# Rebalanced schedule for the first two blocks: attention pair types and PSUM banks, Q stacking engine, FFN weight-split slots, late gate/up scale, and a split first gate/up product

A Trainium2 kernel in raw Bass, reviewed for correctness before it was run.

## The reference

~~~python
import numpy as np
import jax
import jax.numpy as jnp
def _softmax(x, axis=-1):
    return jax.nn.softmax(x, axis=axis)
def _gelu(x):
    return jax.nn.gelu(x, approximate=True)
def _silu(x):
    return jax.nn.silu(x)
def _sigmoid(x):
    return jax.nn.sigmoid(x)
def _layernorm(x, axis=-1, eps=1e-05):
    m = jnp.mean(x, axis=axis, keepdims=True)
    v = jnp.var(x, axis=axis, keepdims=True)
    return (x - m) / jnp.sqrt(v + eps)
def _scatter_add(tgt, idx, src, axis=0):
    return tgt.at[idx].add(src)
def _segment_sum(src, seg, n):
    return jax.ops.segment_sum(src, seg, n)
kernel_name = 'mk_lm_tower_d1_tok_ids2048_r4_0e961c'
def setup_inputs(seed: int=0):
    np.random.seed(seed)
    _w = jnp.asarray
    def _rec_inputs():
        import jax
        import jax.numpy as jnp
        _rk = jax.random.key(seed)
        x = jax.random.randint(jax.random.fold_in(_rk, 1), (2, 1024), 0, 128, jnp.int32)
        return x
    x = _rec_inputs()
    def _L0_tok_setup():
        import jax, jax.numpy as jnp
        import numpy as np
        VOCAB = 128
        D_VIS = 512
        D_TXT = 512
        EPS = 1e-06
        VOCAB_OFFSET = 0
        def rms_norm(x, weight, eps):
            xf = x.astype(jnp.float32)
            var = jnp.mean(xf * xf, axis=-1, keepdims=True)
            normed = xf * jax.lax.rsqrt(var + eps)
            if weight is not None:
                normed = normed * weight.astype(jnp.float32)
            return normed.astype(x.dtype)
        key = jax.random.key(seed)
        k_ids, k_emb, k_w, k_proj = jax.random.split(key, 4)
        input_ids = jax.random.randint(k_ids, (8, 1024), 0, VOCAB, dtype=jnp.int64)
        emb_table = jax.random.normal(k_emb, (VOCAB, D_VIS), dtype=jnp.float32) * 0.02
        norm_weight = jnp.ones((D_VIS,), dtype=jnp.float32) + 0.01 * jax.random.normal(k_w, (D_VIS,), dtype=jnp.float32)
        proj_weight = jax.random.normal(k_proj, (D_TXT, D_VIS), dtype=jnp.float32) * 0.02
        return {'input_ids': input_ids, 'emb_table': emb_table, 'norm_weight': norm_weight, 'proj_weight': proj_weight}
    _L0_tok_all = _L0_tok_setup()
    _L0_tok_in = {k: v for k, v in _L0_tok_all.items() if k in ('emb_table', 'norm_weight', 'proj_weight')}
    del _L0_tok_all
    def _L0_attn_setup():
        import math
        import jax, jax.numpy as jnp
        import numpy as np
        B, T, D = (2, 512, 512)
        NH, NKV = (32, 8)
        HD = D // NH
        key = jax.random.key(seed)
        kx, kq, kk, kv, ko = jax.random.split(key, 5)
        s = 1.0 / math.sqrt(D)
        return {'x': jax.random.normal(kx, (B, T, D), dtype=jnp.float32), 'wq': jax.random.normal(kq, (D, NH * HD), dtype=jnp.float32) * s, 'wk': jax.random.normal(kk, (D, NKV * HD), dtype=jnp.float32) * s, 'wv': jax.random.normal(kv, (D, NKV * HD), dtype=jnp.float32) * s, 'wo': jax.random.normal(ko, (NH * HD, D), dtype=jnp.float32) * s}
    _L0_attn_all = _L0_attn_setup()
    _L0_attn_in = {k: v for k, v in _L0_attn_all.items() if k in ('wq', 'wk', 'wv', 'wo')}
    del _L0_attn_all
    def _L0_ffn_setup():
        import jax, jax.numpy as jnp
        import numpy as np
        DIM_IN = 512
        DIM_HIDDEN = 2048
        key = jax.random.key(seed)
        k_x, k_g, k_u, k_d = jax.random.split(key, 4)
        s_in = 1.0 / np.sqrt(DIM_IN)
        s_hid = 1.0 / np.sqrt(DIM_HIDDEN)
        x = jax.random.normal(k_x, (4, 512, DIM_IN), dtype=jnp.float32)
        w_gate = jax.random.uniform(k_g, (DIM_HIDDEN, DIM_IN), jnp.float32, -s_in, s_in)
        w_up = jax.random.uniform(k_u, (DIM_HIDDEN, DIM_IN), jnp.float32, -s_in, s_in)
        w_down = jax.random.uniform(k_d, (DIM_IN, DIM_HIDDEN), jnp.float32, -s_hid, s_hid)
        return {'x': x, 'w_gate': w_gate, 'w_up': w_up, 'w_down': w_down}
    _L0_ffn_all = _L0_ffn_setup()
    _L0_ffn_in = {k: v for k, v in _L0_ffn_all.items() if k in ('w_gate', 'w_up', 'w_down')}
    del _L0_ffn_all
    return {'x': x, 'L0_tok_emb_table': _L0_tok_in['emb_table'], 'L0_tok_norm_weight': _L0_tok_in['norm_weight'], 'L0_tok_proj_weight': _L0_tok_in['proj_weight'], 'L0_attn_wq': _L0_attn_in['wq'], 'L0_attn_wk': _L0_attn_in['wk'], 'L0_attn_wv': _L0_attn_in['wv'], 'L0_attn_wo': _L0_attn_in['wo'], 'L0_ffn_w_gate': _L0_ffn_in['w_gate'], 'L0_ffn_w_up': _L0_ffn_in['w_up'], 'L0_ffn_w_down': _L0_ffn_in['w_down']}
def reference(x, L0_tok_emb_table, L0_tok_norm_weight, L0_tok_proj_weight, L0_attn_wq, L0_attn_wk, L0_attn_wv, L0_attn_wo, L0_ffn_w_gate, L0_ffn_w_up, L0_ffn_w_down):
    import jax
    import jax.numpy as jnp
    def _L0_tok_ref(input_ids, emb_table, norm_weight, proj_weight):
        import jax, jax.numpy as jnp
        import numpy as np
        VOCAB = 128
        D_VIS = 512
        D_TXT = 512
        EPS = 1e-06
        VOCAB_OFFSET = 0
        def rms_norm(x, weight, eps):
            xf = x.astype(jnp.float32)
            var = jnp.mean(xf * xf, axis=-1, keepdims=True)
            normed = xf * jax.lax.rsqrt(var + eps)
            if weight is not None:
                normed = normed * weight.astype(jnp.float32)
            return normed.astype(x.dtype)
        hard_emb = emb_table[input_ids - VOCAB_OFFSET]
        hard_emb_norm = rms_norm(hard_emb, norm_weight, EPS)
        proj = jnp.einsum('bsd,ed->bse', hard_emb_norm, proj_weight)
        return rms_norm(proj, None, EPS)
    def _L0_attn_ref(x, wq, wk, wv, wo):
        import math
        import jax, jax.numpy as jnp
        import numpy as np
        B, T, D = (2, 512, 512)
        NH, NKV = (32, 8)
        HD = D // NH
        bsz, seqlen, _ = x.shape
        q = (x @ wq).reshape(bsz, seqlen, NH, HD).transpose(0, 2, 1, 3)
        k = (x @ wk).reshape(bsz, seqlen, NKV, HD).transpose(0, 2, 1, 3)
        v = (x @ wv).reshape(bsz, seqlen, NKV, HD).transpose(0, 2, 1, 3)
        rep = NH // NKV
        k = jnp.repeat(k, rep, axis=1)
        v = jnp.repeat(v, rep, axis=1)
        att = jnp.einsum('bhqd,bhkd->bhqk', q.astype(jnp.float32), k.astype(jnp.float32)) / math.sqrt(HD)
        mask = jnp.triu(jnp.ones((seqlen, seqlen), dtype=bool), k=1)
        att = jnp.where(mask[None, None, :, :], -jnp.inf, att)
        att = jax.nn.softmax(att, axis=-1)
        y = jnp.einsum('bhqk,bhkd->bhqd', att, v.astype(jnp.float32)).astype(q.dtype)
        y = y.transpose(0, 2, 1, 3).reshape(bsz, seqlen, NH * HD)
        return y @ wo
    def _L0_ffn_ref(x, w_gate, w_up, w_down):
        import jax, jax.numpy as jnp
        import numpy as np
        DIM_IN = 512
        DIM_HIDDEN = 2048
        gate = jnp.einsum('bsd,hd->bsh', x, w_gate)
        up = jnp.einsum('bsd,hd->bsh', x, w_up)
        gated = jax.nn.silu(gate) * up
        return jnp.einsum('bsh,dh->bsd', gated, w_down)
    h = _L0_tok_ref(x, L0_tok_emb_table, L0_tok_norm_weight, L0_tok_proj_weight)
    h = h + _L0_attn_ref(_layernorm(h, axis=-1), L0_attn_wq, L0_attn_wk, L0_attn_wv, L0_attn_wo)
    h = h + _L0_ffn_ref(_layernorm(h, axis=-1), L0_ffn_w_gate, L0_ffn_w_up, L0_ffn_w_down)
    return h
_drawn_inputs = setup_inputs
def setup_inputs(seed=0):
    import zlib
    import numpy as np
    out = dict(_drawn_inputs(seed))
    spreads = {}
    factors = {}
    for name, (base, spread) in spreads.items():
        noise = np.random.default_rng([zlib.crc32(name.encode()), seed]).standard_normal(out[name].shape)
        drawn = base * np.exp(spread * noise) if base else spread * noise
        out[name] = jnp.asarray(drawn.astype(out[name].dtype))
    for name, factor in factors.items():
        out[name] = (out[name] * factor).astype(out[name].dtype)
    return out
~~~

## The kernel before

This version passed the check below.

Parts that the change does not touch are left out, as marked.

~~~python
import concourse.bass as bass
from concourse import mybir
from contextlib import ExitStack
ALU = mybir.AluOpType
ACT = mybir.ActivationFunctionType
AX = mybir.AxisListType
F32 = mybir.dt.float32
F16 = mybir.dt.float16
BF16 = mybir.dt.bfloat16
I32 = mybir.dt.int32
U32 = mybir.dt.uint32
P = 128
B, SEQ, VOCAB, D = 2, 1024, 128, 512
HEADS, KV, HD = 32, 8, 16
HID = 2048
TOK = B * SEQ
DC = D // P
HC = HID // P
TILES = TOK // P
BLK = 256
TPB = BLK // P
BLOCKS = TOK // BLK
REP = HEADS // KV
UPT = KV
UPB = UPT * TPB
GW = REP * P
PVW = 2 * HD + 1
SLOTS = HC + 4 * TPB
CH = 1024
NCH = 24
SHIFT = 3 * CH
STK = 64
MROW = 48
RING = 3
VFW = HD + 1
HALF_PAIRS = (9, 11, 12, 13, 14, 15)
TAIL_PAIRS = (9,)
DVE_STACK = UPB + 6
EARLY = 8
EPS_RMS, EPS_LN = 1e-6, 1e-5
NEG = -3.0e38
X_UP = 2.0 ** 11
C_UP = 32.0
QKV_UP = 512.0
ONE_K = 2.0 ** 14
SEEN_MAX = 1.5
TINY = 1e-30
FIRST_SLOTS = dict(yt=(11, 18), wo=(13, 19), h1=(16, 20), ln=(17, 20), rs=(19, 20), xhat=(19, 20), xn=(20, 21), xl=(21, 21), fetch=(17, 20), m=(22, 3))
SECOND_SLOTS = dict(yt=(15, 20), wo=(16, 21), h1=(17, 21), ln=(17, 21), rs=(17, 21), xhat=(17, 21), xn=(19, 23), xl=(19, 23), fetch=(18, 22), m=(22, 3))
LATER_SLOTS = dict(yt=(13, 20), wo=(14, 21), h1=(15, 21), ln=(15, 21), rs=(16, 21), xhat=(16, 21), xn=(18, 23), xl=(18, 23), fetch=(18, 22), m=(22, 3))
HI_FIRST = {3: 0, 6: 1, 8: 2, 10: 3, 13: 4, 17: 5, 21: 6, 22: 7}
LOW_FIRST = {4: (0,), 7: (1,), 9: (2,), 11: (3,), 13: (4,), 21: (5,), 22: (6,), 23: (7,)}
HI_NEXT = dict(zip((0, 1, 3, 5, 7, 8, 10, 11, 13, 14, 15, 16, 17, 18, 19, 20), range(EARLY, NCH)))
FILL = {14: 2, 15: 2, 20: 8, 21: 5}
SECOND_MAX_SLOT = 4
WARM = 8
COUNT_ORDER = (0, 2, 1, 3)
WO_SCALE_SLOT = 0
WO_HIGH_SLOTS = (1, 2)
LEAD_FILL = 10
GU_FILL = {0: 16, 1: 14, 2: 10, 3: 9, **{s: 1 for s in range(4, 12)}}
GU_GRAM = {s: (32 + 8 * s, 40 + 8 * s) for s in range(4, 12)}
GU_DIAG_SLOT, GU_SUM_SLOT = 12, 13
WO_LOW_SLOTS = (5, 10)
GROUP_SLOTS = range(3, 6)
GRAM = {17: (0, 18), 18: (18, 34), 19: (34, 64)}
DN_BOUND_SLOT, DN_SUM_SLOT, DN_MAX_SLOT, DN_SCALE_SLOT = 20, 21, 22, 3
GU_SCALE_SLOT = 13
PIECES = ((0, 5), (5, 10), (10, 14), (14, 16))
RSQRT_MAGIC = float(0x5F3759DF - (1 << 22) - (1 << 31))
NEWTON = 3
def lm_block(nc, x_col, embT, emb, nw, projT, wqkv, wo, ffn_w, out, tok_tab, l_tab0, l_tab1, g_tab0, g_tab1):
    ctx = ExitStack()
    with ctx:
        def sb(name, width, dt):
            return ctx.enter_context(nc.sbuf_tensor(name, [P, width], dt))
        def sem(name):
            return ctx.enter_context(nc.semaphore(name))
        wbuf = sb("ffn_weights", 2 * NCH * CH + SHIFT, F16)
        gated = sb("gated_split", 2 * HC * BLK, F16)
        gth, gtl = (gated[:, i * HC * BLK:(i + 1) * HC * BLK].rearrange("p (j n) -> p j n", j=HC) for i in (0, 1))
# ... lines 82 to 84 left out
        xTh, xTl = ([act[:, b * 2048 + i * 1024:b * 2048 + (i + 1) * 1024].rearrange("p (c n) -> p c n", c=DC)
                     for b in (0, 1)] for i in (0, 1))
        h1 = [act[:, 4096 + i * 1024:4096 + (i + 1) * 1024].bitcast(F32) for i in range(4)]
        QG = [sb(f"token_rows{i}", 3072, F16) for i in range(TPB)]
        h0g = [QG[k][:, 2048:3072].bitcast(F32) for k in range(TPB)]
        Qst = sb("q_stack", RING * 256, F16)
        E = [sb(f"weights{i}", GW, F32) for i in range(RING)]
        WT = sb("weights_split", 2 * RING * GW, F16)
# ... lines 93 to 119 left out
        def half(i, h):
            return wbuf[:, i * 2 * CH + h * CH:i * 2 * CH + (h + 1) * CH]
        def gu_w(j, up, c, h):
            return half(j, h)[:, up * 512 + c * P:up * 512 + (c + 1) * P]
        def dn_w(j, h):
# ... lines 125 to 177 left out
        ps = ctx.enter_context(nc.psum_tensor("banks", [P, 8 * 512], F32))
# ... lines 179 to 184 left out
        def wo_bank(t):
            return b_S[0] if t == 1 else tail(t)
        def pv_bank(pair):
            if pair in TAIL_PAIRS:
                return b_tail
            return f_bank[1] if pair < UPB // 2 and pair % 2 == 1 else b_PV
        def wide(V):
            return V < 2 * UPB and V // 2 not in HALF_PAIRS
        def halves(V):
            return sum(not wide(u) for u in range(V))
        def lag(V):
            return 2 if wide(V) else 3
        def y_count(t):
            return t - TPB + 1
        def ev_slot(pair):
            return 2 * (pair % (UPB // 2)) + 1 + lag(2 * pair)
        x_in, emb_in, embT_in, nw_in, w_in, wo_in = (sem(n) for n in ("x_in", "emb_in", "embT_in", "nw_in", "wqkv_in", "wo_in"))
        proj_in = [sem(f"proj{i}_in") for i in range(DC)]
        ffn_in = [sem(f"ffn_pair{i}_in") for i in range(12)]
        consts, vstep = sem("consts"), sem("vector_step")
        tab = {n: sem("tab_" + n) for n in (
            "onehot", "counts", "counts_ev", "ssq", "pmean", "projc", "eT", "p", "pcT", "pcT_ev", "kv", "qm", "cols",
            "h0", "kh", "vh", "kl", "vl", "qh", "qlow", "zeroed", "ones", "qkv_sq", "qkv_sum", "wo_sq", "wo_sum", "scaled",
            "wo_hi", "wo_lo", "nseen", "diag",
            "key", "perm", "seen_mm", "index", "kn", "kn_ev", "kb", "kb_ev", "kb_ev_act", "qT", "qT_ev", "s_tab", "scan", "groups",
            "filler", "onsum", "vf", "gu_gram", "gu_diag", "gu_sum", "gu_scaled", "gstep", "gram", "dn_diag", "dn_sum", "dn_max", "dn_scaled")}
        tok_out, g_out = sem("token_table_written"), [sem(f"group_table{b}_written") for b in range(2)]
        l_out = [[sem(f"local_table{b}_{i}_written") for i in range(4)] for b in range(2)]
        split_hi, split_lo = sem("split_hi"), sem("split_lo")
        rows_in, mL_in, mG_in = ([sem(f"{n}{k}_in") for k in range(TPB)] for n in ("token_rows", "local_max", "group_max"))
        m_rdy, mstep = sem("m_ready"), sem("m_step")
        q_tr, q_st, scores, exp_done, w_rdy = (sem(n) for n in ("q_transposed", "q_stacked", "scores_ready", "exp_done", "w_ready"))
        wt_hi, wt_lo, pv_rdy, pv_ev = (sem(n) for n in ("wt_hi", "wt_lo", "pv_ready", "pv_evacuated"))
        rd_rdy, num_rdy, y_rdy = sem("rden_ready"), sem("num_ready"), sem("y_ready")
        yt_rdy, yt_hi, yt_lo = sem("yT_ready"), sem("yT_hi"), sem("yT_lo")
        wo_rdy, h1_rdy, xn_rdy = sem("wo_ready"), sem("h1_ready"), sem("xn_ready")
        xt_rdy, xt_hi, xt_lo = sem("xT_ready"), sem("xT_hi"), sem("xT_lo")
        gu_rdy, th_rdy, a_rdy, g2_rdy = sem("gu_ready"), sem("tanh_ready"), sem("act_gate_ready"), sem("gated_ready")
        gt_hi, gt_lo = sem("gated_hi"), sem("gated_lo")
        dn_rdy, fin_rdy = sem("down_ready"), sem("out_ready")
        stored = [sem("stored0"), sem("stored1")]
        def col(i, n=1):
# ... lines 227 to 232 left out
        POWQ, POWV, POWWO, POWG, POWD = 40, 42, 43, 44, 47
# ... lines 234 to 237 left out
        def _(sp):
# ... lines 239 to 252 left out
            def write_groups(b):
                g_dram = (g_tab0, g_tab1)[b].rearrange("(x j) h -> x (j h)", x=P)
                sp.wait_ge(tab["groups"], b + 1)
                sp.dma_start(g_dram, gpre[b]).then_inc(g_out[b], 16)
            sp.dma_start(t_wo, wo).then_inc(wo_in, 16)
            for i in range(4):
                load_pair(i)
# ... lines 260 to 265 left out
            write_local(1)
            sp.wait_ge(tab["wo_sq"], 1 + EARLY // 2)
            sp.wait_ge(tab["qkv_sq"], 3)
            load_pair(8)
# ... lines 270 to 275 left out
            for t in range(TILES):
                sp.wait_ge(fin_rdy, t + 1)
                sp.dma_start(out[t * P:(t + 1) * P, :], outs[t % 2]).then_inc(stored[t % 2], 16)
            for k in range(TPB):
                sp.wait_ge(stored[k], 16 * BLOCKS)
        @block.gpsimd
        def _(pool):
            g = nc.gpsimd
            g.iota(t_iota_r, [[1, P]], base=0, channel_multiplier=0, allow_small_or_imprecise_dtypes=True)
            g.iota(t_u256, [[1, 1]], base=0, channel_multiplier=1, allow_small_or_imprecise_dtypes=True).then_inc(consts, 1)
            g.memset(t_tri, 1.0).then_inc(tab["filler"], 1)
            g.memset(ones32, 1.0).then_inc(tab["ones"], 1)
            g.memset(ident[:, :], 0.0)
# ... lines 289 to 329 left out
            pool.wait_ge(tab["vl"], 1)
            g.tensor_tensor(Vf3[:, :, 0:HD], Va3[:, :, 0:HD], Va3[:, :, HD:2 * HD], ALU.add).then_inc(tab["vf"], 1)
            pool.wait_ge(tok_out, 16)
            pool.wait_ge(tab["index"], 1)
# ... lines 334 to 344 left out
            def phase(n, att, ffn, m):
                at = (FIRST_SLOTS, SECOND_SLOTS, LATER_SLOTS)[min(n, 2)]
                for s in range(SLOTS):
# ... lines 348 to 352 left out
                    if att and 1 <= s <= UPB and not wide(n * UPB + s - 1):
                        V = n * UPB + s - 1
# ... lines 355 to 388 left out
        def _(actq):
# ... lines 390 to 401 left out
            def weight_squares(i):
                lo, hi = ((256, 768), (0, 128), (128, 256))[i]
                a.activation((act[:, 8448:8448 + 2048], t_junk[:, 2560:3072], t_junk[:, 3072:3584])[i]
                             .rearrange("p (k n) -> p k n", k=DC), t_w[:, :, lo:hi], ACT.Square,
                             accum_out=pm[:, 32 + i:33 + i]).then_inc(tab["qkv_sq"], 1)
            actq.wait_ge(w_in, 16)
            weight_squares(1)
# ... lines 409 to 438 left out
            actq.wait_ge(wo_in, 16)
            a.activation(t_sq[:, 0:2 * CH], t_wo, ACT.Square, accum_out=pm[:, 35:36]).then_inc(tab["wo_sq"], 1)
            for i in range(EARLY // 2):
                actq.wait_ge(ffn_in[i], 16)
                if i > 0:
                    actq.wait_ge(tab["wo_sq"], i)
                a.activation(t_sq[:, (i + 1) % 2 * 2 * CH:((i + 1) % 2 + 1) * 2 * CH], raw_pair(i), ACT.Square, accum_out=pm[:, 36 + i:37 + i]).then_inc(tab["wo_sq"], 1)
            def wo_high(i):
                if i == 0:
                    actq.wait_ge(tab["scaled"], 1)
                w = DC * D // 2
                a.activation(Wo[:, i * w:(i + 1) * w], t_wo[:, i * w:(i + 1) * w], ACT.Copy, scale=s_wo).then_inc(tab["wo_hi"], 1)
            def split_high(i):
                actq.wait_ge(ffn_in[i // 2], 16)
                if i == 0:
                    actq.wait_ge(tab["scaled"], 1)
                if i == EARLY:
                    actq.wait_ge(tab["gu_scaled"], 2)
                if i == 16:
                    actq.wait_ge(tab["dn_scaled"], 1)
                if i >= 2:
                    actq.wait_ge(split_lo, i - 1)
                a.activation(half(i, 0), raw(i), ACT.Copy, scale=s_gu[i // EARLY] if i < 16 else s_d).then_inc(split_hi, 1)
            def stack(V):
                actq.wait_ge(q_tr, V + 1)
                if V >= RING:
                    actq.wait_ge(scores, V - RING + 1)
                r = V % RING
                a.activation(Qst[:, r * 256:(r + 1) * 256], b_Q[:, 0:256], ACT.Copy).then_inc(q_st, 1)
            def phase(n, att, ffn, m):
                at = (FIRST_SLOTS, SECOND_SLOTS, LATER_SLOTS)[min(n, 2)]
                for s in range(SLOTS):
                    if n == 1 and s == 0:
                        stack(UPB)
                    if att and s + 1 < UPB and n * UPB + s + 1 < DVE_STACK:
                        stack(n * UPB + s + 1)
                    if ffn and 1 <= s <= HC:
                        j = s - 1
                        i = m * HC + j
                        actq.wait_ge(gu_rdy, i + 1)
                        if i == 0:
                            actq.wait_ge(g_out[1], 16)
                        if i > 1:
                            actq.wait_ge(a_rdy, i - 1)
                        a.activation(th[j % 2], f_bank[j % 3][:, 0:BLK], ACT.Tanh, scale=c_tanh[j // EARLY]).then_inc(th_rdy, 1)
                    if att and s < UPB:
                        V = n * UPB + s
                        actq.wait_ge(scores, V + 1)
                        if V >= RING and wide(V - RING):
                            actq.wait_ge(pv_rdy, V - RING + 1)
                        elif V >= RING:
                            actq.wait_ge(wt_lo, halves(V - RING + 1))
                        a.activation(E[V % RING][:, :], b_S[V % 2], ACT.Exp, scale=c_exp).then_inc(exp_done, 1)
                    if ffn and 1 <= s <= HC:
                        j = s - 1
                        actq.wait_ge(g2_rdy, m * HC + j + 1)
                        a.activation(gth[:, j, :], g2[j % 2], ACT.Copy).then_inc(gt_hi, 1)
                    if att and 1 <= s <= UPB and not wide(n * UPB + s - 1):
                        V = n * UPB + s - 1
# ... lines 498 to 517 left out
                    for k in range(TPB):
# ... lines 519 to 526 left out
                        if att and s == at["xn"][k]:
# ... lines 528 to 532 left out
                            if n >= 2:
                                actq.wait_ge(gu_rdy, (n - 1) * HC)
                            a.activation(xTh[n % 2][:, :, k * P:(k + 1) * P], tail(t).rearrange("p (c n) -> p c n", c=DC),
                                         ACT.Copy, scale=X_UP).then_inc(xt_hi, 1)
                    if n == 0:
                        if s in WO_HIGH_SLOTS:
# ... lines 539 to 549 left out
        def _(dve):
# ... lines 551 to 595 left out
            link(v.tensor_tensor(t_onsum, on4[:, :, 0:2, :], on4[:, :, 2:4, :], ALU.add))
            v.tensor_tensor(t_onsum[:, :, 0, :], t_onsum[:, :, 0, :], t_onsum[:, :, 1, :], ALU.add).then_inc(tab["onsum"], 1)
            for k in range(DC):
                dve.wait_ge(tab["pmean"], k + 1)
# ... lines 600 to 660 left out
            def scan(b):
                L = (L0, L1)[b].rearrange("p (i j h) -> p i j h", i=16, j=8)
                S = ps[:, :].rearrange("p (h j i) -> p i j h", h=HEADS, j=8)
                dve.wait_ge(tab["s_tab"], b + 1)
                v.tensor_copy(L[:, 0], S[:, 0]).then_inc(tab["scan"], 1)
                for i in range(1, 16):
                    dve.wait_ge(tab["scan"], 16 * b + i)
                    v.tensor_tensor(L[:, i], S[:, i], L[:, i - 1], ALU.max).then_inc(tab["scan"], 1)
            def group_step(i, b=1):
                G = gpre[b].rearrange("p (j h) -> p j h", j=8)
                top = (L0, L1)[b].rearrange("p (i j h) -> p i j h", i=16, j=8)[:, 15]
                X = gtwo.rearrange("p (j h) -> p j h", j=8)
                if i == 0:
                    dve.wait_ge(tab["scan"], 16 * b + 16)
                    v.memset(G[:, 0, :], NEG)
                    for first in (G, X):
                        v.tensor_tensor(first[:, 1:3, :], top[:, 0:2, :], top[:, 0:1, :].broadcast_to([P, 2, HEADS]), ALU.max)
                    v.tensor_tensor(X[:, 3:8, :], top[:, 2:7, :], top[:, 1:6, :], ALU.max).then_inc(tab["gstep"], 1)
                elif i == 1:
                    dve.wait_ge(tab["gstep"], 2 * b + 1)
                    v.tensor_tensor(G[:, 3:8, :], X[:, 3:8, :], X[:, 1:6, :], ALU.max).then_inc(tab["gstep"], 1)
                else:
                    dve.wait_ge(tab["gstep"], 2 * b + 2)
                    v.tensor_tensor(G[:, 5:8, :], G[:, 5:8, :], G[:, 1:4, :], ALU.max).then_inc(tab["groups"], 1)
            def wo_scale():
                dve.wait_ge(tab["wo_sum"], 1)
                v.tensor_copy(pm[:, 44:45], f_bank[0][:, 0:1])
                link(v.tensor_reduce(pm[:, 45:46], f_bank[0][:, 1:1 + EARLY // 2], AX.X, ALU.add))
                root_powers(POWWO, pm[:, 44:46], 2)
                v.tensor_scalar(sc[:, 11:13], sc[:, 60:62], 2.0 ** 14, None, ALU.mult)
                v.tensor_scalar(r_ga, sc[:, 61:62], 1.0, None, ALU.mult)
                v.tensor_scalar(c_vo, pw(POWV), pw(POWWO), 2.0 ** -14 / QKV_UP, ALU.mult, ALU.mult).then_inc(tab["scaled"], 1)
            def wo_low(i):
                dve.wait_ge(tab["wo_hi"], i + 1)
                w = DC * D // 2
                v.scalar_tensor_tensor(Wo[:, DC * D + i * w:DC * D + (i + 1) * w], t_wo[:, i * w:(i + 1) * w], s_wo,
                                       Wo[:, i * w:(i + 1) * w], ALU.mult, ALU.subtract).then_inc(tab["wo_lo"], 1)
            def gate_up_diag():
                dve.wait_ge(tab["gu_gram"], 1)
                v.tensor_tensor(t_gu_diag, f_bank[2][:, 0:P], ident[:, :], ALU.mult).then_inc(tab["gu_diag"], 1)
            def weight_scales():
                dve.wait_ge(tab["gu_sum"], 1)
                link(v.tensor_reduce(pm[:, 46:47], b_tail[:, P:2 * P], AX.X, ALU.max))
                root_powers(POWG + 1, pm[:, 46:47], 1)
                v.tensor_scalar(s_gu[1], sc[:, 60:61], 2.0 ** 14, None, ALU.mult).then_inc(tab["gu_scaled"], 1)
                v.tensor_scalar(sc[:, 26:28], sc[:, POWG:POWG + 2], 2.0 ** -26, None, ALU.mult)
                v.tensor_tensor(sc[:, 30:31], pw(POWG), pw(POWG + 1), ALU.max)
                link(v.tensor_tensor(sc[:, 31:32], r_ga, sc[:, 60:61], ALU.min))
                v.tensor_scalar(c_gu, sc[:, 30:31], sc[:, 30:31], None, ALU.mult)
                link(v.tensor_scalar(sc[:, 32:34], sc[:, POWG:POWG + 2], sc[:, 31:32], None, ALU.mult))
                link(v.tensor_tensor(sc[:, 34:36], sc[:, 32:34], sc[:, 32:34], ALU.mult))
                v.tensor_scalar(sc[:, 28:30], sc[:, 34:36], 2.0 ** -47, None, ALU.mult).then_inc(tab["gu_scaled"], 1)
                dve.wait_ge(tab["gu_scaled"], 2)
            def down_bound():
                dve.wait_ge(tab["gram"], 1)
                v.tensor_tensor(t_diag32, f_bank[2][:, 0:P], ident[:, :], ALU.mult).then_inc(tab["dn_diag"], 1)
            def down_max():
                dve.wait_ge(tab["dn_sum"], 1)
                v.tensor_reduce(pm[:, 51:52], f_bank[2][:, P:2 * P], AX.X, ALU.max).then_inc(tab["dn_max"], 1)
            def down_scale():
                dve.wait_ge(tab["dn_max"], 1)
                root_powers(POWD, pm[:, 51:52], 1)
                v.tensor_scalar(s_d, sc[:, 60:61], 2.0 ** 14, None, ALU.mult)
                v.tensor_scalar(c_out, c_gu, pw(POWD), 2.0 ** -18, ALU.mult, ALU.mult).then_inc(tab["dn_scaled"], 1)
            scan(0)
            for i in range(3):
                group_step(i, 0)
            scan(1)
            def split_low(i):
                dve.wait_ge(split_hi, i + 1)
                if i > 0:
                    dve.wait_ge(split_lo, i)
                v.scalar_tensor_tensor(half(i, 1), raw(i), s_gu[i // EARLY] if i < 16 else s_d, half(i, 0), ALU.mult,
                                       ALU.subtract).then_inc(split_lo, 1)
            def place_max(t):
                k = t % TPB
                u = 16 * (t // TPB + 1)
                dve.wait_ge(mL_in[k], u)
                dve.wait_ge(mG_in[k], u)
                v.tensor_tensor(mL[k][:, :], mL[k][:, :], mG[k][:, :], ALU.max).then_inc(mstep, 1)
                dve.wait_ge(mstep, 2 * t + 1)
                dve.wait_ge(rows_in[k], u)
# ... lines 743 to 754 left out
            def store_rows(t):
                k = t % TPB
                dve.wait_ge(dn_rdy, t + 1)
                if t >= TPB:
                    dve.wait_ge(stored[k], 16 * (t // TPB))
                v.scalar_tensor_tensor(outs[k], f_bank[1 + k], c_out, h1[t % 4], ALU.mult, ALU.add).then_inc(fin_rdy, 1)
            def phase(n, att, ffn, m):
                at = (FIRST_SLOTS, SECOND_SLOTS, LATER_SLOTS)[min(n, 2)]
                for s in range(SLOTS):
                    if n == 2 and s == 0:
                        store_rows(0)
                    if n >= 2 and s == 0:
                        store_rows(n * TPB - 3)
                    if att and s + 1 < UPB and n * UPB + s + 1 >= DVE_STACK:
                        stack(n * UPB + s + 1)
                    if ffn and 1 <= s <= HC:
                        j = s - 1
                        i = m * HC + j
                        dve.wait_ge(th_rdy, i + 1)
                        v.scalar_tensor_tensor(ag[j % 2], th[j % 2], 1.0, f_bank[j % 3][:, 0:BLK], ALU.add,
                                               ALU.mult).then_inc(a_rdy, 1)
                        dve.wait_ge(a_rdy, i + 1)
                        if i > 1:
                            dve.wait_ge(gt_lo, i - 1)
                        v.scalar_tensor_tensor(g2[j % 2], f_bank[j % 3][:, BLK:2 * BLK], c_pair[j // EARLY], ag[j % 2],
                                               ALU.mult, ALU.mult).then_inc(g2_rdy, 1)
                    if att and s < UPB:
                        V = n * UPB + s
# ... lines 783 to 806 left out
                    for k in range(TPB):
# ... lines 808 to 812 left out
                        if att and s == at["h1"][k]:
# ... lines 814 to 817 left out
                            if t >= 4:
                                dve.wait_ge(fin_rdy, t - 3)
                            v.scalar_tensor_tensor(h1[t % 4], wo_bank(t), c_vo, h0g[k], ALU.mult, ALU.add).then_inc(h1_rdy, 1)
                        if att and s == at["ln"][k]:
                            dve.wait_ge(h1_rdy, t + 1)
                            link(v.bn_stats(ln[:, 0:6], h1[t % 4]))
                            link(v.bn_aggr(ln[:, 6:8], ln[:, 0:6]))
                            link(v.tensor_scalar(ln[:, 8:9], ln[:, 7:8], 0.5, 0.5 * EPS_LN, ALU.mult, ALU.add))
                        if att and s == at["rs"][k]:
                            rsqrt(ln[:, 8:9], ln[:, 9:10], ln[:, 10:11])
                        if att and s == at["xhat"][k]:
                            if t > 0:
                                dve.wait_ge(xt_rdy, t)
                            v.tensor_scalar(xn[:, :], h1[t % 4], ln[:, 6:7], ln[:, 9:10], ALU.subtract,
                                            ALU.mult).then_inc(xn_rdy, 1)
                        if att and s == at["xl"][k]:
                            dve.wait_ge(xt_hi, t + 1)
                            v.scalar_tensor_tensor(xTl[n % 2][:, :, k * P:(k + 1) * P], tail(t).rearrange("p (c n) -> p c n", c=DC),
                                                   X_UP, xTh[n % 2][:, :, k * P:(k + 1) * P], ALU.mult, ALU.subtract).then_inc(xt_lo, 1)
                    if att and s == at["m"][0] and n + 1 < BLOCKS:
                        place_max((n + 1) * TPB)
                    if att and n > 0 and s == at["m"][1]:
                        place_max(n * TPB + 1)
                    if ffn and m > 0 and s == 20:
                        store_rows(m * TPB)
                    if att and n > 0 and s == 23 and n + 1 < BLOCKS:
                        stack((n + 1) * UPB)
                    if n == 0 and s == GU_SCALE_SLOT:
                        weight_scales()
                    if n == 0:
                        for i in LOW_FIRST.get(s, ()):
                            split_low(i)
                        if s in GROUP_SLOTS:
                            group_step(s - GROUP_SLOTS[0])
                    if n == 1 and s - 1 in HI_NEXT:
                        split_low(HI_NEXT[s - 1])
                    if n == 0 and s == SECOND_MAX_SLOT:
                        place_max(1)
                    if n == 0 and s == WO_SCALE_SLOT:
                        wo_scale()
                    if n == 0 and s == GU_DIAG_SLOT:
                        gate_up_diag()
                    if n == 0 and s in WO_LOW_SLOTS:
# ... lines 861 to 874 left out
        def _(pe):
            t = nc.tensor
            on = t_on.rearrange("p (t u) -> p t u", t=TILES)
            pe.wait_ge(tab["filler"], 1)
            for _ in range(WARM):
                t.matmul(bank[7], t_onesrow, t_onesrow.unsqueeze(1).broadcast_to([P, 4, P]), start=True, stop=True)
# ... lines 881 to 883 left out
            for q in COUNT_ORDER:
                b, top = divmod(q, 2)
                if top:
                    pe.wait_ge(tab["onsum"], 1)
                    t.matmul(bank[q], t_onsum[:, b, 0, :], t_tri[:, P:P + 512], start=True, stop=False)
                for e in range(4):
# ... lines 890 to 923 left out
            pe.wait_ge(tab["ones"], 1)
            t.matmul(bank[2][:, 0:3], ones32, pm[:, 32:35], start=True, stop=True).then_inc(tab["qkv_sum"], 1)
            q_product(2)
            q_product(3).then_inc(tab["qm"], 1)
# ... lines 928 to 977 left out
            pe.wait_ge(tab["scan"], 32)
            pe.wait_ge(tab["wo_sq"], 1 + EARLY // 2)
            t.matmul(f_bank[0][:, 0:1 + EARLY // 2], ones32, pm[:, 35:36 + EARLY // 2], start=True, stop=True).then_inc(tab["wo_sum"], 1)
            def gate_up_gram(lo, hi):
                for u in range(lo, hi):
# ... lines 983 to 1012 left out
            def values(V):
# ... lines 1014 to 1016 left out
                if V % 2 == 0 and V >= UPB:
                    pe.wait_ge(pv_ev, V // 2 - (V // 2 - 1 in TAIL_PAIRS or V // 2 in TAIL_PAIRS))
                r = V % RING
                if wide(V):
                    pe.wait_ge(w_rdy, V + 1)
                    if V == 0:
                        pe.wait_ge(tab["vf"], 1)
                    for h in range(REP):
                        o = pv_bank(V // 2)[:, ((V % 2) * REP + h) * VFW:((V % 2) * REP + h + 1) * VFW]
                        last = t.matmul(o, E[r][:, h * P:(h + 1) * P], Vf3[:, gr, :], start=True, stop=True)
                    last.then_inc(pv_rdy, 1)
                    return
                pe.wait_ge(wt_lo, halves(V + 1))
                for h in range(REP):
                    o = pv_bank(V // 2)[:, ((V % 2) * REP + h) * PVW:((V % 2) * REP + h + 1) * PVW]
                    t.matmul(o, WTh[r][:, h * P:(h + 1) * P], Va3[:, gr, :], start=True, stop=False)
                    last = t.matmul(o, WTl[r][:, h * P:(h + 1) * P], Va3[:, gr, :], start=False, stop=True)
                last.then_inc(pv_rdy, 1)
            def gate_up(m, s):
                i = m * HC + s
                if s == 0:
                    pe.wait_ge(xt_hi, m * TPB + TPB)
                    pe.wait_ge(xt_lo, m * TPB + 1)
                    if m > 0:
                        pe.wait_ge(g2_rdy, i)
                if s == 2 and m == 0:
                    pe.wait_ge(tab["dn_max"], 1)
                if s in (1, 2) and m > 0:
                    pe.wait_ge(fin_rdy, (m - 1) * TPB + s)
                if s >= 3:
                    pe.wait_ge(g2_rdy, i - 2)
                if m == 0:
                    pe.wait_ge(split_lo, s + 1)
                for up in range(2):
                    o = f_bank[s % 3][:, up * BLK:(up + 1) * BLK]
                    for c in range(DC):
                        wh, wl = (gu_w(s, up, c, h) for h in (0, 1))
                        t.matmul(o, wh, xTh[m % 2][:, c, :], start=c == 0, stop=False)
                        t.matmul(o, wl, xTh[m % 2][:, c, :], start=False, stop=False)
                    if s == 0 and up == 0:
                        pe.wait_ge(xt_lo, m * TPB + TPB)
                    for c in range(DC):
                        last = t.matmul(o, gu_w(s, up, c, 0), xTl[m % 2][:, c, :], start=False, stop=c == DC - 1)
                last.then_inc(gu_rdy, 1)
            def phase(n, att, ffn, m):
                at = (FIRST_SLOTS, SECOND_SLOTS, LATER_SLOTS)[min(n, 2)]
                for s in range(SLOTS):
                    if ffn and m == 0 and s == 0:
                        gate_up(0, 0)
                        turn(UPB)
                    if att and s < UPB:
                        score(n * UPB + s)
                    if att and s + 1 < UPB:
                        turn(n * UPB + s + 1)
                    for u in range(UPB):
                        if att and s == u + lag(n * UPB + u):
                            values(n * UPB + u)
                    if n == 0 and s == GU_SUM_SLOT:
                        pe.wait_ge(tab["gu_diag"], 1)
                        t.matmul(b_tail[:, P:2 * P], ones32, t_gu_diag, start=True, stop=True).then_inc(tab["gu_sum"], 1)
                    for k in range(TPB):
                        tl = n * TPB + k
                        if att and s == at["yt"][k]:
                            if tl < TPB:
                                pe.wait_ge(pv_ev, 4 * tl + 4)
                            else:
                                pe.wait_ge(y_rdy, y_count(tl))
                            if tl > 1:
                                pe.wait_ge(xt_lo, tl)
                            if tl == TPB:
                                pe.wait_ge(pv_ev, TAIL_PAIRS[-1] + 1)
                            for c in range(DC):
                                last = t.transpose(tail(tl)[:, c * P:(c + 1) * P], y[k][:, c * P:(c + 1) * P], ident[:, :])
                            last.then_inc(yt_rdy, 1)
                        if att and s == at["wo"][k]:
                            if tl == 1:
                                pe.wait_ge(yt_hi, tl + 1)
# ... lines 1094 to 1114 left out
                    if n == 0:
                        narrow_fill(GU_FILL.get(s, 0))
                    if n == 0 and s in GU_GRAM:
                        last = gate_up_gram(*GU_GRAM[s])
                        if s == max(GU_GRAM):
                            last.then_inc(tab["gu_gram"], 1)
                    if n == 0 and s == DN_SUM_SLOT:
                        pe.wait_ge(tab["dn_diag"], 1)
                        t.matmul(f_bank[2][:, P:2 * P], ones32, t_diag32, start=True, stop=True).then_inc(tab["dn_sum"], 1)
                    if n == 0:
                        for _ in range(FILL.get(s, 0)):
                            t.matmul(f_bank[2] if s < min(GRAM) else f_bank[1], id16[:, :], cT[:, 0:512], start=True, stop=True)
                    if n == 0 and s in GRAM:
                        for u in range(*GRAM[s]):
                            if u % 16 == 0:
                                pe.wait_ge(ffn_in[8 + u // 16], 16)
                            w = raw_pair(8 + u // 16).bitcast(BF16)[:, 2 * (u % 16) * P + 1:2 * (u % 16 + 1) * P:2]
                            last = t.matmul(f_bank[2][:, 0:P], w, w, start=u == 0, stop=u == 63)
                        if s == max(GRAM):
                            last.then_inc(tab["gram"], 1)
                    if ffn and s < HC and (m > 0 or s > 0):
                        gate_up(m, s)
                    if ffn and m == 0 and s >= HC:
                        q = s - HC
                        pe.wait_ge(gt_lo, 2 * q + 2)
                        pe.wait_ge(split_lo, 16 + q + 1)
                        for k in range(TPB):
                            if q == 0:
                                pe.wait_ge(g2_rdy, 14 + k)
                            for j in (2 * q, 2 * q + 1):
                                o = f_bank[1 + k]
                                hh, hl = (w[:, j, k * P:(k + 1) * P] for w in (gth, gtl))
                                t.matmul(o, hh, dn_w(j, 0), start=j == 0, stop=False)
                                t.matmul(o, hh, dn_w(j, 1), start=False, stop=False)
                                last = t.matmul(o, hl, dn_w(j, 0), start=False, stop=j == HC - 1)
                            if q == 7:
                                last.then_inc(dn_rdy, 1)
                    if ffn and m > 0 and s >= HC:
                        k, q = divmod(s - HC, 4)
                        if q == 0:
                            pe.wait_ge(g2_rdy, m * HC + 14 + k)
                        if k == 0:
                            pe.wait_ge(gt_lo, m * HC + 4 * q + 4)
# ... lines 1158 to 1172 left out
def kernel(**inputs):
# ... lines 1174 to 1196 left out
    for name, a in lay.items():
        a = np.ascontiguousarray(a)
        arrays[f"in_{name}"] = a
        args.append(nc.dram_tensor(f"in_{name}", a.shape, mybir.dt.from_np(a.dtype), kind="ExternalInput").ap())
    args.append(nc.dram_tensor("out_rows_dram", (TOK, D), F32, kind="ExternalOutput").ap())
    args.append(nc.dram_tensor("token_table", (VOCAB, 1536), F32).ap())
    for b in range(B):
        args.append(nc.dram_tensor(f"local_table{b}", (VOCAB * VOCAB, HEADS), F32).ap())
    for b in range(B):
        args.append(nc.dram_tensor(f"group_table{b}", (VOCAB * 8, HEADS), F32).ap())
# ... lines 1207 to 1210 left out
~~~

## The change

The change evens out engine load around the hand-over from block 0 to block 1. More of block 1's pairs use the single fp32 product, the half-precision pairs 9, 11 and 13 go through `b_tail`, and ScalarE takes all Q stacks of the first two blocks. The weight splits of block 0 move later, and those in block 1 become regular, one chunk per slot apart from the extra high split 5 in slot 0. The gate/up scale chain is cut in two, so that only the PSUM maximum stays in block 0 and the scalar work waits for block 1. The first two gate/up products are issued in halves, so that TensorE has work while the first turn and score of block 1 are pending.

~~~diff
--- before.py
+++ after.py
@@ -32,11 +32,10 @@
 STK = 64
 MROW = 48
 RING = 3
 VFW = HD + 1
-HALF_PAIRS = (9, 11, 12, 13, 14, 15)
-TAIL_PAIRS = (9,)
-DVE_STACK = UPB + 6
+HALF_PAIRS = (9, 11, 13, 15)
+TAIL_PAIRS = (9, 11, 13)
 EARLY = 8
 EPS_RMS, EPS_LN = 1e-6, 1e-5
 NEG = -3.0e38
 X_UP = 2.0 ** 11
@@ -44,29 +43,29 @@
 QKV_UP = 512.0
 ONE_K = 2.0 ** 14
 SEEN_MAX = 1.5
 TINY = 1e-30
-FIRST_SLOTS = dict(yt=(11, 18), wo=(13, 19), h1=(16, 20), ln=(17, 20), rs=(19, 20), xhat=(19, 20), xn=(20, 21), xl=(21, 21), fetch=(17, 20), m=(22, 3))
+FIRST_SLOTS = dict(yt=(11, 18), wo=(13, 19), h1=(16, 20), ln=(17, 20), rs=(19, 20), xhat=(19, 20), xn=(20, 21), xl=(21, 21), fetch=(17, 20), m=(21, 3))
 SECOND_SLOTS = dict(yt=(15, 20), wo=(16, 21), h1=(17, 21), ln=(17, 21), rs=(17, 21), xhat=(17, 21), xn=(19, 23), xl=(19, 23), fetch=(18, 22), m=(22, 3))
 LATER_SLOTS = dict(yt=(13, 20), wo=(14, 21), h1=(15, 21), ln=(15, 21), rs=(16, 21), xhat=(16, 21), xn=(18, 23), xl=(18, 23), fetch=(18, 22), m=(22, 3))
-HI_FIRST = {3: 0, 6: 1, 8: 2, 10: 3, 13: 4, 17: 5, 21: 6, 22: 7}
-LOW_FIRST = {4: (0,), 7: (1,), 9: (2,), 11: (3,), 13: (4,), 21: (5,), 22: (6,), 23: (7,)}
-HI_NEXT = dict(zip((0, 1, 3, 5, 7, 8, 10, 11, 13, 14, 15, 16, 17, 18, 19, 20), range(EARLY, NCH)))
-FILL = {14: 2, 15: 2, 20: 8, 21: 5}
+HI_FIRST = {7: 0, 11: 1, 13: 2, 16: 3, 17: 4}
+LOW_FIRST = {8: (0,), 12: (1,), 13: (2,), 21: (3,), 22: (4,), 23: (5,)}
+HI_NEXT = {i - 6: i for i in range(6, NCH)}
+FILL = {20: 6, 21: 5}
 SECOND_MAX_SLOT = 4
 WARM = 8
 COUNT_ORDER = (0, 2, 1, 3)
 WO_SCALE_SLOT = 0
 WO_HIGH_SLOTS = (1, 2)
-LEAD_FILL = 10
-GU_FILL = {0: 16, 1: 14, 2: 10, 3: 9, **{s: 1 for s in range(4, 12)}}
+LEAD_FILL = 6
+GU_FILL = {0: 14, 1: 12, 2: 9, 3: 9}
 GU_GRAM = {s: (32 + 8 * s, 40 + 8 * s) for s in range(4, 12)}
-GU_DIAG_SLOT, GU_SUM_SLOT = 12, 13
+GU_DIAG_SLOT, GU_SUM_SLOT = 11, 12
 WO_LOW_SLOTS = (5, 10)
 GROUP_SLOTS = range(3, 6)
-GRAM = {17: (0, 18), 18: (18, 34), 19: (34, 64)}
+GRAM = {17: (0, 10), 18: (10, 22), 19: (22, 64)}
 DN_BOUND_SLOT, DN_SUM_SLOT, DN_MAX_SLOT, DN_SCALE_SLOT = 20, 21, 22, 3
-GU_SCALE_SLOT = 13
+GU_SCALE_SLOT = 12
 PIECES = ((0, 5), (5, 10), (10, 14), (14, 16))
 RSQRT_MAGIC = float(0x5F3759DF - (1 << 22) - (1 << 31))
 NEWTON = 3
 def lm_block(nc, x_col, embT, emb, nw, projT, wqkv, wo, ffn_w, out, tok_tab, l_tab0, l_tab1, g_tab0, g_tab1):
@@ -206,9 +205,9 @@
             "onehot", "counts", "counts_ev", "ssq", "pmean", "projc", "eT", "p", "pcT", "pcT_ev", "kv", "qm", "cols",
             "h0", "kh", "vh", "kl", "vl", "qh", "qlow", "zeroed", "ones", "qkv_sq", "qkv_sum", "wo_sq", "wo_sum", "scaled",
             "wo_hi", "wo_lo", "nseen", "diag",
             "key", "perm", "seen_mm", "index", "kn", "kn_ev", "kb", "kb_ev", "kb_ev_act", "qT", "qT_ev", "s_tab", "scan", "groups",
-            "filler", "onsum", "vf", "gu_gram", "gu_diag", "gu_sum", "gu_scaled", "gstep", "gram", "dn_diag", "dn_sum", "dn_max", "dn_scaled")}
+            "filler", "onsum", "vf", "gu_gram", "gu_diag", "gu_sum", "gu_max", "gu_scaled", "gstep", "gram", "dn_diag", "dn_sum", "dn_max", "dn_scaled")}
         tok_out, g_out = sem("token_table_written"), [sem(f"group_table{b}_written") for b in range(2)]
         l_out = [[sem(f"local_table{b}_{i}_written") for i in range(4)] for b in range(2)]
         split_hi, split_lo = sem("split_hi"), sem("split_lo")
         rows_in, mL_in, mG_in = ([sem(f"{n}{k}_in") for k in range(TPB)] for n in ("token_rows", "local_max", "group_max"))
@@ -469,16 +468,18 @@
                 at = (FIRST_SLOTS, SECOND_SLOTS, LATER_SLOTS)[min(n, 2)]
                 for s in range(SLOTS):
                     if n == 1 and s == 0:
                         stack(UPB)
-                    if att and s + 1 < UPB and n * UPB + s + 1 < DVE_STACK:
+                        split_high(5)
+                    if att and n <= 1 and s + 1 < UPB:
                         stack(n * UPB + s + 1)
                     if ffn and 1 <= s <= HC:
                         j = s - 1
                         i = m * HC + j
                         actq.wait_ge(gu_rdy, i + 1)
                         if i == 0:
                             actq.wait_ge(g_out[1], 16)
+                            actq.wait_ge(tab["gu_scaled"], 2)
                         if i > 1:
                             actq.wait_ge(a_rdy, i - 1)
                         a.activation(th[j % 2], f_bank[j % 3][:, 0:BLK], ACT.Tanh, scale=c_tanh[j // EARLY]).then_inc(th_rdy, 1)
                     if att and s < UPB:
@@ -697,11 +698,13 @@
                                        Wo[:, i * w:(i + 1) * w], ALU.mult, ALU.subtract).then_inc(tab["wo_lo"], 1)
             def gate_up_diag():
                 dve.wait_ge(tab["gu_gram"], 1)
                 v.tensor_tensor(t_gu_diag, f_bank[2][:, 0:P], ident[:, :], ALU.mult).then_inc(tab["gu_diag"], 1)
+            def gate_up_max():
+                dve.wait_ge(tab["gu_sum"], 1)
+                v.tensor_reduce(pm[:, 46:47], b_tail[:, P:2 * P], AX.X, ALU.max).then_inc(tab["gu_max"], 1)
             def weight_scales():
-                dve.wait_ge(tab["gu_sum"], 1)
-                link(v.tensor_reduce(pm[:, 46:47], b_tail[:, P:2 * P], AX.X, ALU.max))
+                dve.wait_ge(tab["gu_max"], 1)
                 root_powers(POWG + 1, pm[:, 46:47], 1)
                 v.tensor_scalar(s_gu[1], sc[:, 60:61], 2.0 ** 14, None, ALU.mult).then_inc(tab["gu_scaled"], 1)
                 v.tensor_scalar(sc[:, 26:28], sc[:, POWG:POWG + 2], 2.0 ** -26, None, ALU.mult)
                 v.tensor_tensor(sc[:, 30:31], pw(POWG), pw(POWG + 1), ALU.max)
@@ -764,9 +767,9 @@
                     if n == 2 and s == 0:
                         store_rows(0)
                     if n >= 2 and s == 0:
                         store_rows(n * TPB - 3)
-                    if att and s + 1 < UPB and n * UPB + s + 1 >= DVE_STACK:
+                    if att and n > 1 and s + 1 < UPB:
                         stack(n * UPB + s + 1)
                     if ffn and 1 <= s <= HC:
                         j = s - 1
                         i = m * HC + j
@@ -842,8 +845,10 @@
                         store_rows(m * TPB)
                     if att and n > 0 and s == 23 and n + 1 < BLOCKS:
                         stack((n + 1) * UPB)
                     if n == 0 and s == GU_SCALE_SLOT:
+                        gate_up_max()
+                    if n == 1 and s == 0:
                         weight_scales()
                     if n == 0:
                         for i in LOW_FIRST.get(s, ()):
                             split_low(i)
@@ -1031,24 +1036,25 @@
                     o = pv_bank(V // 2)[:, ((V % 2) * REP + h) * PVW:((V % 2) * REP + h + 1) * PVW]
                     t.matmul(o, WTh[r][:, h * P:(h + 1) * P], Va3[:, gr, :], start=True, stop=False)
                     last = t.matmul(o, WTl[r][:, h * P:(h + 1) * P], Va3[:, gr, :], start=False, stop=True)
                 last.then_inc(pv_rdy, 1)
-            def gate_up(m, s):
+            def gate_up(m, s, ups=(0, 1)):
                 i = m * HC + s
-                if s == 0:
-                    pe.wait_ge(xt_hi, m * TPB + TPB)
-                    pe.wait_ge(xt_lo, m * TPB + 1)
-                    if m > 0:
-                        pe.wait_ge(g2_rdy, i)
-                if s == 2 and m == 0:
-                    pe.wait_ge(tab["dn_max"], 1)
-                if s in (1, 2) and m > 0:
-                    pe.wait_ge(fin_rdy, (m - 1) * TPB + s)
-                if s >= 3:
-                    pe.wait_ge(g2_rdy, i - 2)
-                if m == 0:
-                    pe.wait_ge(split_lo, s + 1)
-                for up in range(2):
+                if ups[0] == 0:
+                    if s == 0:
+                        pe.wait_ge(xt_hi, m * TPB + TPB)
+                        pe.wait_ge(xt_lo, m * TPB + 1)
+                        if m > 0:
+                            pe.wait_ge(g2_rdy, i)
+                    if s == 2 and m == 0:
+                        pe.wait_ge(tab["dn_max"], 1)
+                    if s in (1, 2) and m > 0:
+                        pe.wait_ge(fin_rdy, (m - 1) * TPB + s)
+                    if s >= 3:
+                        pe.wait_ge(g2_rdy, i - 2)
+                    if m == 0:
+                        pe.wait_ge(split_lo, s + 1)
+                for up in ups:
                     o = f_bank[s % 3][:, up * BLK:(up + 1) * BLK]
                     for c in range(DC):
                         wh, wl = (gu_w(s, up, c, h) for h in (0, 1))
                         t.matmul(o, wh, xTh[m % 2][:, c, :], start=c == 0, stop=False)
@@ -1056,15 +1062,19 @@
                     if s == 0 and up == 0:
                         pe.wait_ge(xt_lo, m * TPB + TPB)
                     for c in range(DC):
                         last = t.matmul(o, gu_w(s, up, c, 0), xTl[m % 2][:, c, :], start=False, stop=c == DC - 1)
-                last.then_inc(gu_rdy, 1)
+                if ups[-1] == 1:
+                    last.then_inc(gu_rdy, 1)
             def phase(n, att, ffn, m):
                 at = (FIRST_SLOTS, SECOND_SLOTS, LATER_SLOTS)[min(n, 2)]
                 for s in range(SLOTS):
                     if ffn and m == 0 and s == 0:
-                        gate_up(0, 0)
+                        gate_up(0, 0, (0,))
                         turn(UPB)
+                        gate_up(0, 0, (1,))
+                    if ffn and m == 0 and s == 1:
+                        gate_up(0, 1, (0,))
                     if att and s < UPB:
                         score(n * UPB + s)
                     if att and s + 1 < UPB:
                         turn(n * UPB + s + 1)
@@ -1132,9 +1142,9 @@
                             last = t.matmul(f_bank[2][:, 0:P], w, w, start=u == 0, stop=u == 63)
                         if s == max(GRAM):
                             last.then_inc(tab["gram"], 1)
                     if ffn and s < HC and (m > 0 or s > 0):
-                        gate_up(m, s)
+                        gate_up(m, s, (1,) if m == 0 and s == 1 else (0, 1))
                     if ffn and m == 0 and s >= HC:
                         q = s - HC
                         pe.wait_ge(gt_lo, 2 * q + 2)
                         pe.wait_ge(split_lo, 16 + q + 1)
~~~

## The check

The check is the build for the chip, then a run in the instruction-level simulator with its race detector on. The run must end, and the outputs must be finite and agree with the reference within bounds. The ways it can end:

A. it passes
B. a data race: two accesses to the same memory (SBUF, PSUM or DRAM) that nothing orders, a PSUM bank conflict among them
C. a semaphore race: a wait that different increments can meet, or an increment or clear that is not ordered with a wait and can change what the wait sees
D. deadlock or hang: instructions wait on each other for ever, whether the build finds the cycle, the simulator stops, or the run times out
E. NaN or inf turns up in an output or on the way
F. wrong values: finite, but they differ from the reference by more than the check allows
G. a read of memory that was never written or still holds another tile's data, or an access out of bounds
H. the build refuses the kernel: no space, an operand or instruction that the hardware rules do not allow, or a check of the builder such as low-precision accumulation
I. the chip stops the program with an error

## The review, before the run

Constants: `UPB`=16, `SLOTS`=24, `RING`=3. Block 1 holds V=16..31, pairs 8..15.

**PV banks.** Pairs 8, 10, 12, 14 are wide (lag 2) and 9, 11, 13, 15 half (lag 3). Value slots are 2,3 | 5,6 | 6,7 | 9,10 | 10,11 | 13,14 | 14,15 | 17,18. The `u` loop keeps V order in shared slots, so `pv_rdy` stays in order. `ev_slot` gives 3, 6, 7, 10, 11, 14, 15, 18.
- `b_tail`: pair 11 waits `pv_ev` >= 10, so pair 9 is out. Pair 13 waits 12, so pair 11 is out.
- `b_PV`: pair 10 waits 9, pair 12 waits 11, pair 14 waits 13, pair 15 waits 15. The previous user is evacuated each time.
- Tile 2's transposes into `tail(2)` wait for `TAIL_PAIRS[-1] + 1` = 14. That evacuation is in slot 14 and the transposes are in slot 15.

Tile 3 now has the wide/half/wide/half pattern that tile 2 already had. The unseen evacuation and `y_rdy` code therefore meets no new kind of tile.

**E and WT rings.** `exp` of V waits `pv_rdy` when V-3 is wide, otherwise `wt_lo` >= `halves(V-2)`. Both are produced in earlier slots. V=31 reuses the split slot of V=22, and `exp(31)` has already waited `pv_rdy` >= 29.

**Q stacking.** ScalarE covers V=16 in block 1 slot 0 and 17..31 under `n <= 1`. VectorE takes 32 in slot 23 and the rest under `n > 1`. No V is skipped or doubled. The change of engine at 32 is chained through `q_tr` and `scores`.

**Weight splits.** High order is 0..4 (`HI_FIRST`), 5 (explicit), 6..23 (`HI_NEXT` slots 0..17). Low order is 0..5, then 6..23 in slots 1..18. Raw chunk i appears to sit three `CH` above its halves. That matches the waits `split_lo` >= i-1 before a high write and `split_lo` >= i before a low write. Gate/up s needs `split_lo` >= s+1, while VectorE is five chunks ahead. Down q=7 needs 24, reached in slot 18.

**Least trusted place.** VectorE reaches `split_low(5)` in block 0 slot 23 and waits `split_hi` >= 6. That increment comes from `split_high(5)` in ScalarE's block 1 slot 0, behind `stack(UPB)`.
- The stack needs `turn(16)`, which needs `gate_up(0, 0, (0,))` and tile 2's row maximum.
- The gate/up half needs `xt_hi` >= 2, `xt_lo` >= 2 and `split_lo` >= 1. VectorE's share is done by slot 21.
- `place_max(2)` moved to slot 21, also before slot 23.
- `split_high(5)` itself needs `split_lo` >= 4, which slot 21 gives.

No edge returns to VectorE after slot 23, so there is no cycle. The body of `turn` is not shown, which leaves some doubt.

**Scale chain.** Gram ends in slot 11, diagonal in 11, sum in 12, maximum in 12. `pm[:, 46:47]` then waits for `weight_scales` in block 1 slot 0, and no visible write touches it between. Users are ordered: chunk 8 waits `gu_scaled` >= 2, the first Tanh now waits for it too, and `c_pair` and `c_out` are used later on VectorE. The first Tanh is in ScalarE slot 1. VectorE slot 0 needs only `exp(16)` from ScalarE slot 0, so this closes. `b_tail` is read earlier than before, still ahead of tile 1's transposes, which wait `pv_ev` >= 8.

**Split gate/up.** The `(0,)` half takes every wait and no increment. The `(1,)` half takes none and raises `gu_rdy` once. Its start flag may clear the bank's bits because the first half's sum is complete. `f_bank[1]` is free at slot 1: pair 7 was evacuated before tile 1's transposes, and the later fillers are on the same engine.

**Other.** Fewer fillers remove no ordering. `GRAM` still covers 0..64 and waits for each weight pair. One more semaphore leaves the visible total near 135. Numerics move towards fp32. Unseen aliases of `t_gu_diag` and any unseen use of `DVE_STACK` remain small risks.

Chances: A 0.75, B 0.07, C 0.03, D 0.07, E 0.01, F 0.03, G 0.01, H 0.02, I 0.01.

Forecast: A.

## The result

The version passed the check.

## An earlier try

An earlier version of this change read memory that it had not written, or went out of bounds:

~~~text
RuntimeError: Attempt to read data for sbuf tensor scales (id: 37) accessed memory that's uninitialized
~~~

From that version to this one:

~~~diff
--- before.py
+++ after.py
@@ -472,18 +472,19 @@
                         split_high(5)
                     if att and n <= 1 and s + 1 < UPB:
                         stack(n * UPB + s + 1)
                     if ffn and 1 <= s <= HC:
                         j = s - 1
                         i = m * HC + j
                         actq.wait_ge(gu_rdy, i + 1)
                         if i == 0:
                             actq.wait_ge(g_out[1], 16)
+                            actq.wait_ge(tab["gu_scaled"], 2)
                         if i > 1:
                             actq.wait_ge(a_rdy, i - 1)
                         a.activation(th[j % 2], f_bank[j % 3][:, 0:BLK], ACT.Tanh, scale=c_tanh[j // EARLY]).then_inc(th_rdy, 1)
                     if att and s < UPB:
                         V = n * UPB + s
                         actq.wait_ge(scores, V + 1)
                         if V >= RING and wide(V - RING):
                             actq.wait_ge(pv_rdy, V - RING + 1)
                         elif V >= RING:
~~~

## Which parts matter

Each of these was run through the same check:

- the change without its part at lines 1060 to 1136 (from `last.then_inc(gu_rdy, 1)`) of the kernel before: passed the check

## Why

**The late scale chain and the first Tanh.** The runs decide this place. The earlier try lacked only the ScalarE line `actq.wait_ge(tab["gu_scaled"], 2)` under `if i == 0:`. It stopped with `sbuf tensor scales (id: 37) accessed memory that's uninitialized`, and with the line the version passes. The line stands directly before the Tanh with `scale=c_tanh[j // EARLY]`, so that Tanh is the reader. The definitions of `c_tanh` and `sc` are left out.

The old code needed no such line. `weight_scales()` ran in block 0, slot 13, and ended with `dve.wait_ge(tab["gu_scaled"], 2)`. VectorE reached the second `xt_lo` in slot 21, `gate_up(0, 0)` waits for `xt_lo` >= 2, and the Tanh waits for `gu_rdy`. The order came transitively. `HI_NEXT` also mapped slot 0 to chunk 8, whose high split waits for `gu_scaled` >= 2.

The change removes both. `weight_scales()` now runs in block 1, slot 0, after `xt_lo` 2, so `gu_rdy` can reach 1 without it. Chunk 8 moves to slot 2, behind the slot 1 Tanh.

The count of 2 matters. The first increment stands on `s_gu[1]`, before `sc[:, 26:28]` and `sc[:, 28:30]` are written, so a wait for 1 could pass too early (not run). One wait at `i == 0` is enough, because later Tanhs follow it in ScalarE's program order.

No cycle follows. `weight_scales()` in VectorE's slot 0 precedes the ScalarE slot 1 Tanh that waits for it. From ScalarE in block 1, slot 0 visibly needs only slot 0 work.

**The split chain.** `gate_up_max()` reduces `b_tail` into `pm[:, 46:47]` in block 0, and `weight_scales()` waits for `gu_max` >= 1. The visible later writer, `down_max`, uses `pm[:, 51:52]`. The `gu_max` wait orders this read directly. Dropping it need not open a race: `split_low(2)` in slot 13 waits for the `split_lo` that `split_low(1)` raises after the maximum in VectorE's slot 12, so a visible wait already lies between (not run).

**PV banks.** Pairs 9, 11 and 13 share `b_tail`. The `pv_ev` expression gives 8, 10 and 12 for them, so pair 9 is out before pair 11 and pair 11 before pair 13. For pairs 10, 12, 14 and 15 in `b_PV` it gives 9, 11, 13 and 15. The wait before tile 2's transposes is `TAIL_PAIRS[-1] + 1`, which moved from 10 to 14 with the tuple. A literal 10 could have let slot 15's transposes race pair 13's evacuation, if `tail(2)` is `b_tail` (not run; `tail` is left out).

**Split 5.** VectorE's `split_low(5)` in block 0, slot 23 waits for `split_high(5)` in ScalarE's block 1, slot 0. That waits for `split_lo` >= 4, raised by chunk 3 in VectorE's slot 21. The VectorE work it visibly needs precedes slot 23.

**The split gate/up.** The change without its part at lines 1060 to 1136 also passed, so issuing the first two products in halves is not needed to pass the check. With it, `if ups[-1] == 1:` keeps one `gu_rdy` increment per product. An increment in each half would let a Tanh run early (not run). The second half's start flag is harmless to the first: by the Trainium skill's page "PSUM — Partial Sum Buffer" it clears written-bits, not data, and the first half's sum is complete.

**Not settled.** The bodies of `turn`, `link`, `root_powers` and the `y` code are left out. No run isolates the pair retyping, the move of Q stacking or the new split slots.

## On a chip

No run on a chip is shown. By the Trainium skill's page "VectorE: DVE Perf Modes", a VectorE instruction can read stale data from the one before it when no semaphore stands between, so the moved chain in `weight_scales()` rests on `link` and `root_powers`, whose bodies are left out.

## The review in hindsight

The forecast was right. The step that decided it is in the scale-chain paragraph: "the first Tanh now waits for it too", followed by the check that VectorE slot 0 needs only `exp(16)`. These two close the missing order and the possible cycle.

The flaw is one of weight. The review named `split_low(5)` as the least trusted place and gave the Tanh wait one clause and a short cycle check. It did not work out why that wait had become necessary. The earlier try shows it was the line that kept the version alive.

The diff shows this before any run. `weight_scales()` moves from slot 13, before the `xt_lo` that `gate_up` waits for, to a place behind it. `HI_NEXT` moves chunk 8 from slot 0 to slot 2, so ScalarE's other wait on `gu_scaled` now comes after the first Tanh.

The bank counts for pairs 10 to 15 and the single `gu_rdy` increment agree with the code. The run with lines 1060 to 1136 left out adds that the check passes without the split product.

## What to carry to other kernels

When a producer moves later in its engine's program, list every reader, on other engines and on its own, and ask which wait orders each one now. A reader with no wait of its own may have been covered only by a chain through another semaphore, or by a later-use wait that happened to come first, and one reordering can remove both. In the earlier try this showed as a read of a never-written scale, and one explicit wait on the producer's semaphore, at its full count, cured it.
